# A change to a kernel

A Trainium2 kernel in Tile for eight cores. Each change is traced through the code before it is run; then its result is given, and at the end why.

## The inputs

From the reference program:

~~~python
kernel_name = 'mk_seq_preln_d1_jaxref_r8_9670b2'
~~~

The reference program's inputs, by name, type and shape, before any split over the cores:

~~~text
L0_attn_x: bfloat16 [16, 256, 128]
L0_attn_Wq: bfloat16 [128, 128]
L0_attn_Wk: bfloat16 [128, 128]
L0_attn_Wv: bfloat16 [128, 128]
L0_attn_Wo: bfloat16 [128, 128]
L0_ffn_Wqkv: bfloat16 [6, 128, 3072]
L0_ffn_q_scale: bfloat16 [6, 64]
L0_ffn_k_scale: bfloat16 [6, 64]
L0_ffn_Wo: bfloat16 [6, 1024, 128]
L0_ffn_ln_g: bfloat16 [6, 128]
L0_ffn_ln_b: bfloat16 [6, 128]
L0_ffn_W1: bfloat16 [6, 128, 682]
L0_ffn_b1: bfloat16 [6, 682]
L0_ffn_W2: bfloat16 [6, 341, 128]
L0_ffn_b2: bfloat16 [6, 128]
~~~

## The kernel

This version passes the check below.

~~~python
import contextlib
import math
import ml_dtypes
import numpy as np
from concourse import mybir
from concourse.alu_op_type import AluOpType as Alu
F32 = mybir.dt.float32
BF = mybir.dt.bfloat16
Act = mybir.ActivationFunctionType
AX = mybir.AxisListType
DEPTH = 6
NEG = -1.0e30
def input_shard_spec():
    return {"L0_attn_x": (("core_a", "core_b", "hbm"), None, None)}
def _consts():
    cols = {}
    parts = []
    def add(name, arr):
        a = np.zeros((128, arr.shape[1]), np.float32)
        a[: arr.shape[0]] = arr
        o = sum(p.shape[1] for p in parts)
        cols[name] = (o, arr.shape[1])
        parts.append(a)
    add("ident", np.eye(128))
    add("ones", np.full((128, 128), 1.0 / 128))
    p = np.arange(128)
    E = np.zeros((128, 8, 128))
    Fm = np.zeros((128, 8, 128))
    for c in range(8):
        for half in range(2):
            E[half * 64:(half + 1) * 64, c, 2 * c + half] = 1
            Fm[2 * c + half, c, half * 64:(half + 1) * 64] = 1
    add("E", E.reshape(128, 1024))
    add("F", Fm.reshape(128, 1024))
    e2 = np.zeros((128, 2))
    e2[:64, 0] = 1
    e2[64:, 1] = 1
    add("e2", e2)
    m = np.zeros((128, 2, 4, 2, 32), np.float32)
    a = p % 32
    b = np.arange(32)
    m[:, :, :, 0, :] = np.where(b[None, :] < a[:, None], NEG, 0)[:, None, None]
    m[:, :, :, 1, :] = np.where(b[None, :] > a[:, None], NEG, 0)[:, None, None]
    m[:32, 0, :, 0, :] = NEG
    add("lmask", m.reshape(128, 512))
    tri = np.where(p[None, :] > p[:, None], NEG, 0)
    add("tri", tri)
    return np.concatenate(parts, 1).astype(ml_dtypes.bfloat16), cols
def _rope():
    half = np.arange(0, 64, 2, dtype=np.float64)
    inv = 1.0 / 10000.0 ** (half / 64)
    t = np.arange(256, dtype=np.float64)
    fr = t[:, None] * inv[None, :]
    base = (half + 0.4 * 64) / (1.4 * 64)
    power = (t - 128) / 16
    sc = base[None, :] ** power[:, None]
    cos, sin = np.cos(fr), np.sin(fr)
    out = np.zeros((128, 4, 256), np.float32)
    for which in range(2):
        s = sc if which == 0 else 1.0 / sc
        C = np.concatenate([cos * s, cos * s], 1).T
        S = np.concatenate([-sin * s, sin * s], 1).T
        out[:64, 2 * which] = C
        out[64:, 2 * which] = C
        out[:64, 2 * which + 1] = S
        out[64:, 2 * which + 1] = S
    return out.reshape(128, 1024)
def kernel(tc, ins, outs):
    with contextlib.ExitStack() as es:
        _Kernel(tc, ins, outs, es).run()
CH = [(0, 128), (128, 256), (341, 469), (469, 597), (256, 341), (597, 682)]
LNS = 65536.0
class _Kernel:
    def __init__(self, tc, ins, outs, es):
        self.tc, self.nc, self.ins, self.out = tc, tc.nc, ins, outs[0]
        self.cst = es.enter_context(tc.sbuf_pool(name="cst", bufs=1))
        self.wp = es.enter_context(tc.sbuf_pool(name="wp", bufs=3))
        self.wk = es.enter_context(tc.sbuf_pool(name="wk", bufs=2))
        self.ps = es.enter_context(tc.psum_pool(name="ps", bufs=3))
        self.W = {}
    def bank(self, tag, name, dt=F32):
        bufs = {"u": 3, "s": 3, "o": 2}[tag]
        return self.ps.tile([128, 512 if dt == F32 else 1024], dt, name=name, tag="ps_" + tag, bufs=bufs)
    def C(self, name, rows=128):
        o, n = self.cc[name]
        return self.cb[:rows, o:o + n]
    def pc(self, i, l):
        return self.pcol[:, i, l:l + 1]
    def setup(self):
        nc, ins, cst = self.nc, self.ins, self.cst
        cb_np, self.cc = _consts()
        cdram = nc.inline_tensor(cb_np, name="cbf")
        rdram = nc.inline_tensor(_rope(), name="rope")
        nc.scalar.preload_act_table_set("natural_log_exp_and_others")
        self.xrow = cst.tile([128, 2, 2, 128], BF, name="xrow")
        self.cb = cst.tile([128, cb_np.shape[1]], BF, name="cb")
        self.w0 = cst.tile([128, 4, 128], BF, name="w0")
        nc.sync.dma_start(self.xrow[:, 0], ins["L0_attn_x"][0, :, :].rearrange("(p i) d -> p i d", i=2))
        nc.scalar.dma_start(self.cb[:, 0:256], cdram[:, 0:256])
        for i, n in enumerate(["Wq", "Wk", "Wv", "Wo"]):
            (nc.sync if i % 2 else nc.scalar).dma_start(self.w0[:, i, :], ins["L0_attn_" + n][:, :])
        nc.sync.dma_start(self.xrow[:, 1], ins["L0_attn_x"][1, :, :].rearrange("(p i) d -> p i d", i=2))
        nc.sync.dma_start(self.cb[:, 256:], cdram[:, 256:])
        NR = 128 * 4 + 128 + 128 + 682 + 128
        prow = cst.tile([6, NR], BF, name="prow")
        off = 0
        poff = {}
        for key, src in (("qs", "L0_ffn_q_scale"), ("ks", "L0_ffn_k_scale")):
            poff[key] = off
            for r in range(2):
                nc.gpsimd.dma_start(prow[:, off + 64 * r:off + 64 * r + 64], ins[src][:, :])
            off += 128
            poff[key + "s"] = off
            for r in range(2):
                nc.gpsimd.dma_start(prow[:, off + 64 * r:off + 64 * r + 32], ins[src][:, 32:64])
                nc.gpsimd.dma_start(prow[:, off + 64 * r + 32:off + 64 * r + 64], ins[src][:, 0:32])
            off += 128
        for key, src, n in (("g", "L0_ffn_ln_g", 128), ("b", "L0_ffn_ln_b", 128), ("b1", "L0_ffn_b1", 682),
                            ("b2", "L0_ffn_b2", 128)):
            poff[key] = off
            nc.gpsimd.dma_start(prow[:, off:off + n], ins[src][:, :])
            off += n
        self.prow, self.poff = prow, poff
        self.rope = cst.tile([128, 4, 256], F32, name="rope")
        self.load_layer(0)
        nc.sync.dma_start(self.rope[:], rdram[:, :].rearrange("p (a b) -> p a b", a=4))
        self.load_layer(1)
        self.load_layer(2)
        self.epsb = cst.tile([128, 1], F32, name="epsb")
        nc.vector.memset(self.epsb[:], 1e-5)
        self.kb = cst.tile([128, 2], F32, name="kb")
        nc.vector.memset(self.kb[:, 0:1], 0.5 * math.log(LNS))
        nc.vector.memset(self.kb[:, 1:2], 0.5 * math.log(LNS) + math.log(8.0))
        self.xs = {}
        for b in range(2):
            for k in range(2):
                t = cst.tile([128, 256], BF, name="xs%d%d" % (b, k))
                nc.vector.memset(t[64:128, 0:1], 0.0)
                self.xs[b, k] = t
        self.rk = []
        for b in range(2):
            t = cst.tile([128, 256], BF, name="rk%d" % b)
            nc.vector.memset(t[:], 0.0)
            self.rk.append(t)
        self.x1 = [cst.tile([128, 256], F32, name="x1_%d" % b) for b in range(2)]
        self.sres = [cst.tile([128, 256], F32, name="sres%d" % b) for b in range(2)]
        self.mine = cst.tile([128, 2, 256], BF, name="mine")
        self.every = cst.tile([128, 8, 512], BF, name="every")
        self.w0T = cst.tile([128, 4, 128], BF, name="w0T")
        self.w0p = cst.tile([128, 2, 16, 32], BF, name="w0p")
        nc.vector.memset(self.w0p[:], 0.0)
    def params(self):
        nc = self.nc
        pst = self.bank("s", "pst")
        self.pcol = self.cst.tile([128, 13, 6], F32, name="pcol")
        self.lnb = self.cst.tile([128, 6], BF, name="lnb")
        specs = [("qs", 0, 128), ("qss", 0, 128), ("ks", 0, 128), ("kss", 0, 128), ("g", 0, 128), ("b", 0, 128),
                 ("b2", 0, 128)] + [("b1", a, b) for a, b in CH]
        for i, (k, a, b) in enumerate(specs):
            nc.tensor.matmul(pst[:b - a, i * 6:i * 6 + 6], self.prow[:, self.poff[k] + a:self.poff[k] + b],
                             self.ident[:6, :6], start=True, stop=True)
        nc.vector.tensor_copy(self.pcol[:, 0:11, :], pst[:, 0:66].rearrange("p (a b) -> p a b", b=6))
        nc.vector.tensor_copy(self.pcol[:85, 11:13, :], pst[:85, 66:78].rearrange("p (a b) -> p a b", b=6))
        nc.vector.tensor_copy(self.lnb[:], self.pcol[:, 5, :])
    def load_layer(self, l):
        if l >= DEPTH:
            return
        nc, wp, ins = self.nc, self.wp, self.ins
        w = {}
        w["qkv"] = wp.tile([128, 3072], BF, name="qkv")
        nc.sync.dma_start(w["qkv"][:], ins["L0_ffn_Wqkv"][l, :, :])
        w["o"] = wp.tile([128, 8, 128], BF, name="wo")
        src = ins["L0_ffn_Wo"][l, :, :].rearrange("(g j d) n -> j d g n", g=4, j=4)
        for j in range(4):
            half, k = j // 2, j % 2
            nc.sync.dma_start(w["o"][half * 64:half * 64 + 64, k * 4:k * 4 + 4, :], src[j])
        w["1"] = wp.tile([128, 682], BF, name="w1")
        nc.sync.dma_start(w["1"][:], ins["L0_ffn_W1"][l, :, :])
        w["2"] = wp.tile([128, 3, 128], BF, name="w2")
        nc.sync.dma_start(w["2"][:, 0:2, :], ins["L0_ffn_W2"][l, 0:256, :].rearrange("(c p) n -> p c n", p=128))
        nc.sync.dma_start(w["2"][:85, 2, :], ins["L0_ffn_W2"][l, 256:341, :])
        self.W[l] = w
    def prep_layer(self, l, eng):
        if l >= DEPTH:
            return
        nc, wp, w = self.nc, self.wp, self.W[l]
        w["qkB"] = wp.tile([128, 32, 64], BF, name="qkB", bufs=2)
        qk = w["qkv"][:, 0:2048].rearrange("p (h two d) -> p h two d", two=2, d=32)
        eng.tensor_copy(w["qkB"][:, :, 0:32], qk[:, :, 1, :])
        eng.tensor_copy(w["qkB"][:, :, 32:64], qk[:, :, 0, :])
        w["tab"] = wp.tile([128, 4, 256], BF, name="tab", bufs=2)
        for i in (2, 3, 0, 1):
            eng.tensor_scalar(w["tab"][:, i, :], self.rope[:, i, :], self.pc(i, l), None, Alu.mult)
        w["1g"] = wp.tile([128, 682], BF, name="w1g", bufs=2)
        eng.tensor_scalar(w["1g"][:], w["1"][:], self.pc(4, l), None, Alu.mult)
        pb = self.bank("s", "pb")
        for i, (a, b) in enumerate(CH):
            nc.tensor.matmul(pb[:b - a, i:i + 1], w["1"][:, a:b], self.lnb[:, l:l + 1], start=True, stop=True)
        w["bias"] = wp.tile([128, 6], F32, name="bias")
        nc.vector.tensor_tensor(w["bias"][:, 0:4], pb[:, 0:4], self.pcol[:, 7:11, l], Alu.add)
        nc.vector.tensor_tensor(w["bias"][:85, 4:6], pb[:85, 4:6], self.pcol[:85, 11:13, l], Alu.add)
    def layernorm(self, b, src_b, src_sub, out_dt):
        nc, wk = self.nc, self.wk
        pm = self.bank("s", "pm")
        nc.tensor.matmul(pm[:, 0:256], self.ones, src_b, start=True, stop=True)
        xc = wk.tile([128, 256], out_dt, name="xc%s%d" % ("f" if out_dt == F32 else "b", b))
        nc.vector.tensor_tensor(xc[:], src_sub, pm[:, 0:256], Alu.subtract)
        sq = wk.tile([128, 256], BF, name="lnsq%d" % b)
        nc.vector.tensor_tensor(sq[:], xc[:], xc[:], Alu.mult)
        nc.tensor.matmul(pm[:, 256:512], self.ones, sq[:], start=True, stop=True)
        ve = wk.tile([128, 256], F32, name="ve%d" % b)
        nc.scalar.activation(ve[:], pm[:, 256:512], Act.Ln, bias=self.epsb[:])
        rs = wk.tile([128, 256], out_dt, name="rs%s%d" % ("f" if out_dt == F32 else "b", b))
        nc.scalar.activation(rs[:], ve[:], Act.Exp, scale=-0.5)
        return xc, rs
    def shift(self, b, k):
        nc, xs, s = self.nc, self.xs[b, k], self.sres[b]
        nc.vector.tensor_copy(xs[0:64, :], s[0:64, :])
        nc.vector.tensor_copy(xs[64:128, 1:256], s[64:128, 0:255])
        return xs
    def w0_prep(self):
        nc = self.nc
        pw = self.bank("s", "pw", BF)
        for i in range(4):
            nc.tensor.transpose(pw[:, i * 128:(i + 1) * 128], self.w0[:, i, :], self.ident)
        nc.vector.tensor_copy(self.w0T[:], pw[:, 0:512].rearrange("p (a b) -> p a b", a=4))
        nc.vector.tensor_copy(self.w0p[:, :, :, 0:8], self.w0T[:, 0:2, :].rearrange("p a (h d) -> p a h d", d=8))
    def first(self, b):
        nc, wk, ident = self.nc, self.wk, self.ident
        pxt = self.bank("s", "pxt", BF)
        for i in range(2):
            nc.tensor.transpose(pxt[:, i * 128:(i + 1) * 128], self.xrow[:, b, i, :], ident)
        x0 = wk.tile([128, 256], F32, name="x0_%d" % b, bufs=1)
        xb0 = wk.tile([128, 256], BF, name="xb0_%d" % b, bufs=1)
        pv_ = pxt[:, 0:256].rearrange("p (i q) -> p q i", i=2)
        nc.vector.tensor_copy(xb0[:].rearrange("p (q i) -> p q i", i=2), pv_)
        nc.scalar.copy(x0[:].rearrange("p (q i) -> p q i", i=2), pv_)
        yield 1.0
        xc, rs = self.layernorm(b, xb0[:], x0[:], BF)
        xn = wk.tile([128, 256], BF, name="xn0_%d" % b, bufs=1)
        nc.vector.tensor_tensor(xn[:], xc[:], rs[:], Alu.mult)
        yield 1.5
        if b == 0:
            self.w0_prep()
        qkT = wk.tile([128, 2, 4, 256], BF, name="qkT%d" % b, bufs=1, tag="kt%d" % b)
        for g2 in range(2):
            for which in range(2):
                pq = self.bank("u", "pq")
                for k in range(2):
                    g = g2 * 2 + k
                    nc.tensor.matmul(pq[:, k * 256:(k + 1) * 256],
                                     self.w0p[:, which, 4 * g:4 * g + 4, :].rearrange("p a b -> p (a b)"), xn[:],
                                     start=True, stop=True)
                dst = qkT[:, which, 2 * g2:2 * g2 + 2, :].rearrange("p a b -> p (a b)")
                if which == 0:
                    nc.scalar.activation(dst, pq[:], Act.Copy, scale=1.0 / math.sqrt(8.0))
                else:
                    nc.vector.tensor_copy(dst, pq[:])
            yield 1.0
        v9 = wk.tile([128, 2, 16, 9], BF, name="v9_%d" % b, bufs=1)
        nc.gpsimd.memset(v9[:], 1.0)
        pvv = self.bank("u", "pvv")
        for t in range(2):
            nc.tensor.matmul(pvv[:, t * 128:(t + 1) * 128], xn[:, t * 128:(t + 1) * 128], self.w0T[:, 2, :],
                             start=True, stop=True)
        nc.vector.tensor_copy(v9[:, :, :, 0:8], pvv[:, 0:256].rearrange("p (t h d) -> p t h d", t=2, d=8))
        yield 0.5
        po = self.bank("o", "po0")
        nmx = wk.tile([128, 16, 3], F32, name="nmx%d" % b, bufs=1)
        nm1 = wk.tile([128, 16], F32, name="nm1_%d" % b, bufs=1)
        S, P = {}, {}
        def scores(h):
            s = S[h] = self.bank("u", "s0")
            g, j = h // 4, h % 4
            r = slice(32 * j, 32 * j + 8)
            tri2 = self.C("tri").unsqueeze(1).to_broadcast([128, 2, 128])
            nc.tensor.matmul(s[:, 0:512].rearrange("p (a b) -> p a b", b=256)[:, :, 0:128], self.ident, tri2, start=True,
                             stop=False, skip_group_check=True)
            nc.tensor.matmul(s[:, 0:128], qkT[r, 0, g, 0:128], qkT[r, 1, g, 0:128], start=False, stop=False,
                             skip_group_check=True)
            nc.tensor.matmul(s[:, 128:384], qkT[r, 0, g, 128:256], qkT[r, 1, g, 0:256], start=False, stop=True,
                             skip_group_check=True)
            nc.vector.tensor_reduce(nmx[:, h, :], s[:, 0:384].rearrange("p (a b) -> p a b", a=3), AX.X, Alu.max,
                                    negate=True)
            nc.vector.tensor_tensor(nm1[:, h:h + 1], nmx[:, h, 1:2], nmx[:, h, 2:3], Alu.min)
        def soft(h):
            if h % 2 == 0:
                P[h // 2] = wk.tile([128, 1024], BF, name="P0_%d" % b, tag="P%d" % b)[:, 0:768].rearrange("p (a b) -> p a b", a=2)
            p = P[h // 2]
            s = S.pop(h)
            nc.scalar.activation(p[:, h % 2, 0:128], s[:, 0:128], Act.Exp, bias=nmx[:, h, 0:1])
            nc.scalar.activation(p[:, h % 2, 128:384], s[:, 128:384], Act.Exp, bias=nm1[:, h:h + 1])
        def pv(hp):
            p = P.pop(hp)
            ptp = self.bank("s", "ptp", BF)
            for i in range(6):
                nc.tensor.transpose(ptp[:, i * 128:(i + 1) * 128], p[:, i // 3, (i % 3) * 128:(i % 3 + 1) * 128],
                                    ident)
            pt = wk.tile([128, 1280], BF, name="pt0_%d" % b, tag="PT%d" % b)[:, 0:768].rearrange("p (a b) -> p a b", a=2)
            dst = pt.rearrange("p a b -> p (a b)")
            if hp % 3 == 2:
                nc.scalar.copy(dst, ptp[:, 0:768])
            else:
                nc.vector.tensor_copy(dst, ptp[:, 0:768])
            for k in range(2):
                h = 2 * hp + k
                o0 = po[:, h * 9:h * 9 + 9]
                o1 = po[:, 144 + h * 9:144 + h * 9 + 9]
                nc.tensor.matmul(o0, pt[:, k, 0:128], v9[:, 0, h, :], start=True, stop=True)
                nc.tensor.matmul(o1, pt[:, k, 128:256], v9[:, 0, h, :], start=True, stop=False)
                nc.tensor.matmul(o1, pt[:, k, 256:384], v9[:, 1, h, :], start=False, stop=True)
        for h in range(16 + 4):
            if h < 16:
                scores(h)
            if 2 <= h < 18:
                soft(h - 2)
            if h >= 4 and h % 2 == 0 and h - 4 < 16:
                pv((h - 4) // 2)
            yield 1.0
        aT = wk.tile([128, 256], BF, name="aT%d" % b, bufs=1)
        pat = self.bank("s", "pat", BF)
        rd = wk.tile([128, 2, 16], F32, name="rd0_%d" % b, bufs=1)
        pov = po[:, 0:288].rearrange("p (t h d) -> p t h d", t=2, d=9)
        nc.vector.reciprocal(rd[:], pov[:, :, :, 8])
        ar = wk.tile([128, 2, 16, 8], BF, name="ar0_%d" % b, bufs=1)
        for t in range(2):
            nc.vector.tensor_tensor(ar[:, t], pov[:, t, :, 0:8], rd[:, t].unsqueeze(2).to_broadcast([128, 16, 8]),
                                    Alu.mult)
            nc.tensor.transpose(pat[:, t * 128:(t + 1) * 128], ar[:, t].rearrange("p h d -> p (h d)"), ident)
        nc.vector.tensor_copy(aT[:], pat[:, 0:256])
        yield 1.0
        py0 = self.bank("s", "py0")
        nc.tensor.matmul(py0[:, 0:256], self.w0T[:, 3, :], aT[:], start=True, stop=True)
        x1 = self.x1[b]
        nc.vector.tensor_tensor(x1[:], x0[:], py0[:, 0:256], Alu.add)
        nc.vector.tensor_copy(xb0[:], x1[:])
        yield 1.0
        xc, rs = self.layernorm(b, xb0[:], x1[:], F32)
        nc.vector.tensor_tensor(self.sres[b][:], xc[:], rs[:], Alu.mult)
        yield 1.0
    def layer(self, b, l):
        nc, wk, ident, w = self.nc, self.wk, self.ident, self.W[l]
        qkv, qkB, tab = w["qkv"], w["qkB"], w["tab"]
        xs = self.shift(b, 0)
        yield 0.5
        kt = wk.tile([128, 8, 256], BF, name="kt%d" % b, bufs=1, tag="kt%d" % b)
        kh = kt
        qt = wk.tile([128, 8, 256], BF, name="qt%d" % b, bufs=1)
        sq = {}
        def unit(which, c):
            base = 1024 * which + c * 128
            p = self.bank("u", "pAB")
            nc.tensor.matmul(p[:, 0:256], qkv[:, base:base + 128], xs[:], start=True, stop=True)
            nc.tensor.matmul(p[:, 256:512], qkB[:, which * 16 + 2 * c:which * 16 + 2 * c + 2, :].rearrange(
                "p a b -> p (a b)"), xs[:], start=True, stop=True)
            if c % 2:
                ab = wk.tile([128, 512], BF, name="ab%d" % b, bufs=3)
                nc.scalar.copy(ab[:], p[:])
            else:
                ab = p
            if c % 4 == 0:
                sq[which, c // 4] = wk.tile([128, 4, 256], BF, name="sq%d" % b)
            nc.scalar.activation(sq[which, c // 4][:, c % 4, :], p[:, 0:256], Act.Square)
            u = wk.tile([128, 512], BF, name="u%d" % b, bufs=3)
            nc.vector.tensor_tensor(u[:], ab[:], tab[:, 2 * which:2 * which + 2, :].rearrange("p a b -> p (a b)"),
                                    Alu.mult)
            nc.gpsimd.tensor_tensor((qt if which == 0 else kt)[:, c, :], u[:, 0:256], u[:, 256:512], Alu.add)
        for c in range(8):
            unit(1, c)
            yield 0.8
            if c == 3:
                pss = self.bank("s", "pssk")
            if c % 4 == 3:
                for k in range(c - 3, c + 1):
                    nc.tensor.matmul(pss[:, 0:256], self.C("E")[:, k * 128:(k + 1) * 128], sq[1, k // 4][:, k % 4, :],
                                     start=(k == 0), stop=(k == 7))
        ssk = wk.tile([16, 256], F32, name="ssk%d" % b, bufs=1)
        nc.vector.tensor_scalar(ssk[:], pss[:16, 0:256], 1e-24, None, Alu.max)
        lnk = wk.tile([16, 256], F32, name="lnk%d" % b, bufs=1)
        nc.scalar.activation(lnk[:], ssk[:], Act.Ln, scale=LNS)
        rk = self.rk[b]
        nc.scalar.activation(rk[:16, :], lnk[:], Act.Exp, scale=-0.5, bias=self.kb[:16, 0:1])
        yield 0.8
        v4 = wk.tile([128, 8, 256], BF, name="v4_%d" % b, bufs=1)
        wv = qkv[:, 2048:3072].rearrange("p (g j d) -> p j g d", g=4, j=4)
        def values(w2):
            pv = self.bank("u", "pv4")
            for wi in range(2):
                for j in range(4):
                    wd = 2 * w2 + wi
                    nc.tensor.matmul(pv[32 * j:32 * j + 32, wi * 256:wi * 256 + 256],
                                     xs[:, 32 * wd:32 * wd + 32], wv[:, j], start=True, stop=True)
            nc.scalar.copy(v4[:, 2 * w2:2 * w2 + 2, :].rearrange("p a b -> p (a b)"), pv[:])
        def khat(c2):
            pr = self.bank("u", "pr")
            for k in range(2):
                c = 2 * c2 + k
                nc.tensor.matmul(pr[:, k * 256:(k + 1) * 256], self.C("F")[:, c * 128:(c + 1) * 128], rk[:],
                                 start=True, stop=True)
            v = lambda t: t[:, 2 * c2:2 * c2 + 2, :].rearrange("p a b -> p (a b)")
            nc.vector.tensor_tensor(v(kh), v(kt), pr[:], Alu.mult)
        rq = wk.tile([128, 2, 2, 8], F32, name="rq%d" % b, bufs=1)
        def rqn(gp):
            pq = self.bank("s", "pssq")
            pqv = pq[:, 0:16].rearrange("p (h a) -> p h a", h=2)
            for c in range(4):
                for t in range(2):
                    nc.tensor.matmul(pqv[:, :, t * 4 + c], sq[0, gp][:, c, t * 128:(t + 1) * 128], self.C("e2"),
                                     start=True, stop=True)
            ssq = wk.tile([128, 16], F32, name="ssq%d" % b)
            nc.vector.tensor_scalar(ssq[:], pq[:, 0:16], 1e-24, None, Alu.max)
            lnq = wk.tile([128, 16], F32, name="lnq%d" % b)
            nc.scalar.activation(lnq[:], ssq[:], Act.Ln, scale=LNS)
            nc.scalar.activation(rq[:, gp].rearrange("p a b -> p (a b)"), lnq[:], Act.Exp, scale=-0.5,
                                 bias=self.kb[:, 1:2])
        Ps, Pns, PTs, Ss = {}, {}, {}, {}
        def s1(gp, half):
            pS = self.bank("s", "pS")
            nc.tensor.matmul(pS[:], ident, self.C("lmask"), start=True, stop=False, skip_group_check=True)
            hp = slice(64 * half, 64 * half + 64)
            for wd in range(8):
                t, gq = wd // 4, wd % 4
                for c4 in range(4):
                    c = 4 * gp + c4
                    col = (t * 4 + c4) * 64
                    o = slice(32 * gq, 32 * gq + 32)
                    lo = 32 if wd == 0 else 0
                    nc.tensor.matmul(pS[o, col + lo:col + 64], qt[hp, c, 32 * wd:32 * wd + 32],
                                     kh[hp, c, 32 * wd - 32 + lo:32 * wd + 32], start=False, stop=False,
                                     skip_group_check=True)
            nm = wk.tile([128, 8], BF, name="nm%d" % b)
            nc.vector.tensor_reduce(nm[:], pS[:].rearrange("p (a b) -> p a b", b=64), AX.X, Alu.max, negate=True)
            Ss[gp, half] = pS, nm
        def s2(gp, half):
            pS, nm = Ss.pop((gp, half))
            if half == 0:
                Ps[gp] = wk.tile([128, 1024], BF, name="P%d" % b, tag="P%d" % b)[:].rearrange("p (x a h b) -> p x a h b", x=2, a=8, h=2)
            P = Ps[gp]
            nc.tensor.matmul(pS[:], ident, nm[:].unsqueeze(2).to_broadcast([128, 8, 64]), start=False, stop=True,
                             skip_group_check=True)
            sc = wk.tile([128, 8, 64], BF, name="sc%d" % b)
            nc.vector.tensor_tensor(sc[:], pS[:].rearrange("p (a k) -> p a k", k=64),
                                    rq[:, gp, half, :].unsqueeze(2).to_broadcast([128, 8, 64]), Alu.mult)
            nc.scalar.activation(P[:, :, :, half, :].rearrange("p x a b -> p a x b"),
                                 sc[:].rearrange("p a (x b) -> p a x b", x=2), Act.Exp)
        def norm(gp):
            P = Ps.pop(gp)
            den = wk.tile([128, 16], F32, name="den%d" % b)
            P3 = P.rearrange("p x a h b -> p x (a h) b")
            nc.vector.tensor_reduce(den[:], P3.rearrange("p x a b -> p a x b"), AX.XY, Alu.add)
            rden = wk.tile([128, 16], F32, name="rden%d" % b)
            nc.vector.reciprocal(rden[:], den[:])
            Pn = wk.tile([128, 2, 16, 32], BF, name="Pn%d" % b)
            for x_ in range(2):
                nc.gpsimd.tensor_tensor(Pn[:, x_], P3[:, x_], rden[:].unsqueeze(2).to_broadcast([128, 16, 32]),
                                        Alu.mult)
            Pns[gp] = Pn
        def trans(gp):
            Pn = Pns.pop(gp)
            pT = self.bank("s", "pT", BF)
            PT = wk.tile([128, 1280], BF, name="PT%d" % b, tag="PT%d" % b)
            for x_ in range(2):
                for t in range(2):
                    for gh in range(2):
                        a = (t * 2 + gh) * 4
                        o = gh * 512 + (1 - x_) * 256 + t * 128
                        nc.tensor.transpose(pT[:, o:o + 128], Pn[:, x_, a:a + 4, :].rearrange("p a b -> p (a b)"),
                                            ident)
            nc.vector.tensor_copy(PT[:, 0:1024], pT[:])
            PTs[gp] = PT
        OT = wk.tile([128, 2, 4, 256], BF, name="OT%d" % b, bufs=1)
        def pvs(gp):
            PT = PTs.pop(gp)
            pO = [self.bank("o", "pO%d" % k) for k in range(2)]
            for gh in range(2):
                g = 2 * gp + gh
                for wd in range(8):
                    for j in range(4):
                        r = slice(32 * j, 32 * j + 32)
                        st = v4[r, wd, g * 64:g * 64 + 64]
                        po = pO[j % 2][64 * (j // 2):64 * (j // 2) + 64, gh * 256:(gh + 1) * 256]
                        base = gh * 512 + 32 * wd
                        if wd == 7:
                            mv = PT[r, base:base + 32]
                            o_ = po[:, 32 * wd:32 * wd + 32]
                        else:
                            mv = PT[r, base:base + 576].rearrange("p (a k) -> p a k", k=288)[:, :, 0:32]
                            o_ = po[:, 32 * wd:32 * wd + 64].rearrange("p (a k) -> p a k", a=2)
                        nc.tensor.matmul(o_, st, mv, start=(wd == 0 and gh == 0), stop=(wd == 7),
                                         skip_group_check=True)
            for k in range(2):
                nc.scalar.copy(OT[:, k, 2 * gp:2 * gp + 2, :].rearrange("p a b -> p (a b)"), pO[k][:])
        for i in range(4):
            values(i)
            yield 0.5
        for c in range(4):
            unit(0, c)
            if c % 2:
                khat(c // 2)
            yield 1.0
        rqn(0)
        for c in range(4, 8):
            unit(0, c)
            if c % 2:
                khat(c // 2)
            else:
                s1(0, c // 2 - 2)
            yield 1.0
            if c == 5:
                s2(0, 0)
        s2(0, 1)
        rqn(1)
        yield 1.0
        s1(1, 0)
        norm(0)
        yield 1.5
        s1(1, 1)
        s2(1, 0)
        yield 1.5
        s2(1, 1)
        trans(0)
        yield 1.5
        norm(1)
        pvs(0)
        yield 1.5
        py = self.bank("s", "py")
        trans(1)
        for i in range(4):
            nc.tensor.matmul(py[:, 0:256], w["o"][:, (i // 2) * 4 + i % 2, :], OT[:, i // 2, i % 2, :], start=(i == 0), stop=False)
        yield 1.0
        pvs(1)
        yield 1.5
        for i in range(4):
            nc.tensor.matmul(py[:, 0:256], w["o"][:, (i // 2) * 4 + 2 + i % 2, :], OT[:, i // 2, 2 + i % 2, :], start=False, stop=(i == 3))
        sres = self.sres[b]
        nc.vector.tensor_tensor(sres[:], sres[:], py[:, 0:256], Alu.add)
        x2 = self.shift(b, 1)
        yield 1.0
        xc, rs = self.layernorm(b, x2[:], x2[:], BF)
        xn = wk.tile([128, 256], BF, name="xn%d" % b, bufs=1)
        nc.vector.tensor_tensor(xn[:], xc[:], rs[:], Alu.mult)
        yield 1.0
        hid = wk.tile([128, 3, 256], BF, name="hid%d" % b, bufs=1)
        pags, ges = [], []
        for i, (ia, ig) in enumerate(((0, 2), (1, 3), (4, 5))):
            (a0, a1), (g0, g1) = CH[ia], CH[ig]
            n = a1 - a0
            pag = self.bank("u", "pag")
            nc.tensor.matmul(pag[:n, 256:512], w["1g"][:, g0:g1], xn[:], start=True, stop=True)
            nc.tensor.matmul(pag[:n, 0:256], w["1g"][:, a0:a1], xn[:], start=True, stop=True)
            ge = wk.tile([128, 256], BF, name="ge%d" % b, bufs=3)
            nc.scalar.activation(ge[:n], pag[:n, 256:512], Act.Gelu, bias=w["bias"][:n, ig:ig + 1])
            nc.vector.scalar_tensor_tensor(hid[:n, i, :], pag[:n, 0:256], w["bias"][:n, ia:ia + 1], ge[:n], Alu.add,
                                           Alu.mult)
        nc.scalar.preload_act_table_set("natural_log_exp_and_others")
        yield 1.5
        pf = self.bank("s", "pf")
        for i, n in enumerate((128, 128, 85)):
            nc.tensor.matmul(pf[:, 0:256], w["2"][:n, i, :], hid[:n, i, :], start=(i == 0), stop=(i == 2))
        nc.vector.scalar_tensor_tensor(sres[:], pf[:, 0:256], self.pc(6, l), sres[:], Alu.add, Alu.add)
        if b == 1:
            self.load_layer(l + 3)
            self.prep_layer(l + 2, nc.gpsimd)
        yield 1.0
    def last(self, b):
        nc, wk = self.nc, self.wk
        fin = wk.tile([128, 2, 128], BF, name="fin%d" % b, bufs=1)
        tv = lambda t: t[:].rearrange("p (q i) -> p i q", i=2)
        nc.vector.tensor_tensor(fin[:], tv(self.x1[b]), tv(self.sres[b]), Alu.add)
        pfin = self.bank("s", "pfin", BF)
        for i in range(2):
            nc.tensor.transpose(pfin[:, i * 128:(i + 1) * 128], fin[:, i, :], self.ident)
        nc.vector.tensor_copy(self.mine[:, b, :], pfin[:, 0:256])
        yield 1.0
    def stream(self, b):
        yield from self.first(b)
        for l in range(DEPTH):
            yield from self.layer(b, l)
        yield from self.last(b)
    def run(self):
        nc, tc = self.nc, self.tc
        self.setup()
        self.ident, self.ones = self.C("ident"), self.C("ones")
        def extra(g):
            first = True
            n = 0
            for c in g:
                yield c
                n += 1
                if n == 8:
                    self.params()
                    self.prep_layer(0, nc.vector)
                    self.prep_layer(1, nc.gpsimd)
        streams = [extra(self.stream(0)), self.stream(1)]
        t = [0.0, OFFSET]
        with tc.manual_schedule(engines=MANUAL):
            while streams[0] is not None or streams[1] is not None:
                b = min((i for i in range(2) if streams[i] is not None), key=lambda i: t[i])
                try:
                    t[b] += next(streams[b])
                except StopIteration:
                    streams[b] = None
        every = self.every
        with tc.collective(replica_groups=[list(range(8))], shared_outs=[every[:]], sems=1) as col:
            (recv,) = col.sems
            col.remote_dma_broadcast_einops(every[:], self.mine[:].rearrange("p a b -> p (a b)"), remote_sem=recv,
                                            repeat="R p f -> S p R f")
            col.wait_inc(recv, 16, acquire=[every[:]])
        for b in range(2):
            (nc.sync if b else nc.scalar).dma_start(
                self.out[:, :, :].rearrange("(r s) (p i) d -> s p r (i d)", s=2, i=2)[b],
                every[:, :, b * 256:(b + 1) * 256])
OFFSET = 22.0
MANUAL = {mybir.EngineType.Activation}
~~~

## The check

Each version is built for the chip and then run in the instruction-level simulator with its race detector on. The run must end, and the outputs must be finite and agree with the reference within bounds. A version can fail by a data race, a semaphore race, a deadlock, NaN or inf, wrong values, a read of memory that it has not written, or a refusal by the build. The simulator fills memory that was never written with NaN and refuses most reads of bytes that still belong to an earlier tile. Tile gives a tile its slot at its first write; tiles of one tag take their slots in the order in which the code first writes them, while other ready work may be reordered; a deadlock over slots is found when the kernel is built.

## Change 1, to the kernel above

~~~diff
--- before.py
+++ after.py
@@ -78,9 +78,18 @@
         self.wk = es.enter_context(tc.sbuf_pool(name="wk", bufs=2))
         self.ps = es.enter_context(tc.psum_pool(name="ps", bufs=3))
         self.W = {}
+        self.last_tab = None
     def bank(self, tag, name, dt=F32):
         bufs = {"u": 3, "s": 3, "o": 2}[tag]
         return self.ps.tile([128, 512 if dt == F32 else 1024], dt, name=name, tag="ps_" + tag, bufs=bufs)
+    def tab_op(self, ins):
+        if self.last_tab is not None:
+            self.tc.add_manual_dep(ins.ins, self.last_tab.ins.name, mybir.DependencyInfo(
+                mybir.DependencyClass.NoSync, mybir.DependencyReason.DATA), reason="table order")
+        self.last_tab = ins
+        return ins
+    def act(self, *a, **k):
+        return self.tab_op(self.nc.scalar.activation(*a, **k))
     def C(self, name, rows=128):
         o, n = self.cc[name]
         return self.cb[:rows, o:o + n]
@@ -91,7 +100,7 @@
         cb_np, self.cc = _consts()
         cdram = nc.inline_tensor(cb_np, name="cbf")
         rdram = nc.inline_tensor(_rope(), name="rope")
-        nc.scalar.preload_act_table_set("natural_log_exp_and_others")
+        self.tab_op(nc.scalar.preload_act_table_set("natural_log_exp_and_others"))
         self.xrow = cst.tile([128, 2, 2, 128], BF, name="xrow")
         self.cb = cst.tile([128, cb_np.shape[1]], BF, name="cb")
         self.w0 = cst.tile([128, 4, 128], BF, name="w0")
@@ -139,7 +148,7 @@
                 self.xs[b, k] = t
         self.rk = []
         for b in range(2):
-            t = cst.tile([128, 256], BF, name="rk%d" % b)
+            t = cst.tile([128, 2, 256], BF, name="rk%d" % b)
             nc.vector.memset(t[:], 0.0)
             self.rk.append(t)
         self.x1 = [cst.tile([128, 256], F32, name="x1_%d" % b) for b in range(2)]
@@ -209,9 +218,9 @@
         nc.vector.tensor_tensor(sq[:], xc[:], xc[:], Alu.mult)
         nc.tensor.matmul(pm[:, 256:512], self.ones, sq[:], start=True, stop=True)
         ve = wk.tile([128, 256], F32, name="ve%d" % b)
-        nc.scalar.activation(ve[:], pm[:, 256:512], Act.Ln, bias=self.epsb[:])
+        self.act(ve[:], pm[:, 256:512], Act.Ln, bias=self.epsb[:])
         rs = wk.tile([128, 256], out_dt, name="rs%s%d" % ("f" if out_dt == F32 else "b", b))
-        nc.scalar.activation(rs[:], ve[:], Act.Exp, scale=-0.5)
+        self.act(rs[:], ve[:], Act.Exp, scale=-0.5)
         return xc, rs
     def shift(self, b, k):
         nc, xs, s = self.nc, self.xs[b, k], self.sres[b]
@@ -288,8 +297,8 @@
                 P[h // 2] = wk.tile([128, 1024], BF, name="P0_%d" % b, tag="P%d" % b)[:, 0:768].rearrange("p (a b) -> p a b", a=2)
             p = P[h // 2]
             s = S.pop(h)
-            nc.scalar.activation(p[:, h % 2, 0:128], s[:, 0:128], Act.Exp, bias=nmx[:, h, 0:1])
-            nc.scalar.activation(p[:, h % 2, 128:384], s[:, 128:384], Act.Exp, bias=nm1[:, h:h + 1])
+            self.act(p[:, h % 2, 0:128], s[:, 0:128], Act.Exp, bias=nmx[:, h, 0:1])
+            self.act(p[:, h % 2, 128:384], s[:, 128:384], Act.Exp, bias=nm1[:, h:h + 1])
         def pv(hp):
             p = P.pop(hp)
             ptp = self.bank("s", "ptp", BF)
@@ -365,22 +374,17 @@
             nc.vector.tensor_tensor(u[:], ab[:], tab[:, 2 * which:2 * which + 2, :].rearrange("p a b -> p (a b)"),
                                     Alu.mult)
             nc.gpsimd.tensor_tensor((qt if which == 0 else kt)[:, c, :], u[:, 0:256], u[:, 256:512], Alu.add)
-        for c in range(8):
-            unit(1, c)
-            yield 0.8
-            if c == 3:
-                pss = self.bank("s", "pssk")
-            if c % 4 == 3:
-                for k in range(c - 3, c + 1):
-                    nc.tensor.matmul(pss[:, 0:256], self.C("E")[:, k * 128:(k + 1) * 128], sq[1, k // 4][:, k % 4, :],
-                                     start=(k == 0), stop=(k == 7))
-        ssk = wk.tile([16, 256], F32, name="ssk%d" % b, bufs=1)
-        nc.vector.tensor_scalar(ssk[:], pss[:16, 0:256], 1e-24, None, Alu.max)
-        lnk = wk.tile([16, 256], F32, name="lnk%d" % b, bufs=1)
-        nc.scalar.activation(lnk[:], ssk[:], Act.Ln, scale=LNS)
         rk = self.rk[b]
-        nc.scalar.activation(rk[:16, :], lnk[:], Act.Exp, scale=-0.5, bias=self.kb[:16, 0:1])
-        yield 0.8
+        def rkn(gp):
+            pss = self.bank("s", "pssk")
+            for k in range(4 * gp, 4 * gp + 4):
+                nc.tensor.matmul(pss[:, 0:256], self.C("E")[:, k % 4 * 128:(k % 4 + 1) * 128], sq[1, gp][:, k % 4, :],
+                                 start=(k % 4 == 0), stop=(k % 4 == 3))
+            ssk = wk.tile([8, 256], F32, name="ssk%d" % b)
+            nc.vector.tensor_scalar(ssk[:], pss[:8, 0:256], 1e-24, None, Alu.max)
+            lnk = wk.tile([8, 256], F32, name="lnk%d" % b)
+            self.act(lnk[:], ssk[:], Act.Ln, scale=LNS)
+            self.act(rk[:8, gp, :], lnk[:], Act.Exp, scale=-0.5, bias=self.kb[:8, 0:1])
         v4 = wk.tile([128, 8, 256], BF, name="v4_%d" % b, bufs=1)
         wv = qkv[:, 2048:3072].rearrange("p (g j d) -> p j g d", g=4, j=4)
         def values(w2):
@@ -395,7 +399,7 @@
             pr = self.bank("u", "pr")
             for k in range(2):
                 c = 2 * c2 + k
-                nc.tensor.matmul(pr[:, k * 256:(k + 1) * 256], self.C("F")[:, c * 128:(c + 1) * 128], rk[:],
+                nc.tensor.matmul(pr[:, k * 256:(k + 1) * 256], self.C("F")[:, c % 4 * 128:(c % 4 + 1) * 128], rk[:, c // 4, :],
                                  start=True, stop=True)
             v = lambda t: t[:, 2 * c2:2 * c2 + 2, :].rearrange("p a b -> p (a b)")
             nc.vector.tensor_tensor(v(kh), v(kt), pr[:], Alu.mult)
@@ -410,8 +414,8 @@
             ssq = wk.tile([128, 16], F32, name="ssq%d" % b)
             nc.vector.tensor_scalar(ssq[:], pq[:, 0:16], 1e-24, None, Alu.max)
             lnq = wk.tile([128, 16], F32, name="lnq%d" % b)
-            nc.scalar.activation(lnq[:], ssq[:], Act.Ln, scale=LNS)
-            nc.scalar.activation(rq[:, gp].rearrange("p a b -> p (a b)"), lnq[:], Act.Exp, scale=-0.5,
+            self.act(lnq[:], ssq[:], Act.Ln, scale=LNS)
+            self.act(rq[:, gp].rearrange("p a b -> p (a b)"), lnq[:], Act.Exp, scale=-0.5,
                                  bias=self.kb[:, 1:2])
         Ps, Pns, PTs, Ss = {}, {}, {}, {}
         def s1(gp, half):
@@ -441,20 +445,19 @@
             sc = wk.tile([128, 8, 64], BF, name="sc%d" % b)
             nc.vector.tensor_tensor(sc[:], pS[:].rearrange("p (a k) -> p a k", k=64),
                                     rq[:, gp, half, :].unsqueeze(2).to_broadcast([128, 8, 64]), Alu.mult)
-            nc.scalar.activation(P[:, :, :, half, :].rearrange("p x a b -> p a x b"),
+            self.act(P[:, :, :, half, :].rearrange("p x a b -> p a x b"),
                                  sc[:].rearrange("p a (x b) -> p a x b", x=2), Act.Exp)
-        def norm(gp):
-            P = Ps.pop(gp)
-            den = wk.tile([128, 16], F32, name="den%d" % b)
-            P3 = P.rearrange("p x a h b -> p x (a h) b")
-            nc.vector.tensor_reduce(den[:], P3.rearrange("p x a b -> p a x b"), AX.XY, Alu.add)
-            rden = wk.tile([128, 16], F32, name="rden%d" % b)
+        def norm(gp, half, eng):
+            P = Ps[gp]
+            if half == 0:
+                Pns[gp] = wk.tile([128, 2, 8, 2, 32], BF, name="Pn%d" % b)
+            den = wk.tile([128, 8], F32, name="den%d" % b)
+            nc.vector.tensor_reduce(den[:], P[:, :, :, half, :].rearrange("p x a b -> p a x b"), AX.XY, Alu.add)
+            rden = wk.tile([128, 8], F32, name="rden%d" % b)
             nc.vector.reciprocal(rden[:], den[:])
-            Pn = wk.tile([128, 2, 16, 32], BF, name="Pn%d" % b)
-            for x_ in range(2):
-                nc.gpsimd.tensor_tensor(Pn[:, x_], P3[:, x_], rden[:].unsqueeze(2).to_broadcast([128, 16, 32]),
-                                        Alu.mult)
-            Pns[gp] = Pn
+            eng.tensor_tensor(Pns[gp][:, :, :, half, :].rearrange("p x a b -> p a x b"),
+                              P[:, :, :, half, :].rearrange("p x a b -> p a x b"),
+                              rden[:].unsqueeze(2).unsqueeze(3).to_broadcast([128, 8, 2, 32]), Alu.mult)
         def trans(gp):
             Pn = Pns.pop(gp)
             pT = self.bank("s", "pT", BF)
@@ -462,9 +465,9 @@
             for x_ in range(2):
                 for t in range(2):
                     for gh in range(2):
-                        a = (t * 2 + gh) * 4
+                        a = (t * 2 + gh) * 2
                         o = gh * 512 + (1 - x_) * 256 + t * 128
-                        nc.tensor.transpose(pT[:, o:o + 128], Pn[:, x_, a:a + 4, :].rearrange("p a b -> p (a b)"),
+                        nc.tensor.transpose(pT[:, o:o + 128], Pn[:, x_, a:a + 2, :, :].rearrange("p a h b -> p (a h b)"),
                                             ident)
             nc.vector.tensor_copy(PT[:, 0:1024], pT[:])
             PTs[gp] = PT
@@ -490,46 +493,68 @@
                                          skip_group_check=True)
             for k in range(2):
                 nc.scalar.copy(OT[:, k, 2 * gp:2 * gp + 2, :].rearrange("p a b -> p (a b)"), pO[k][:])
-        for i in range(4):
-            values(i)
-            yield 0.5
+        for c in range(4):
+            unit(1, c)
+            yield 1.0
         for c in range(4):
             unit(0, c)
-            if c % 2:
-                khat(c // 2)
+            if c == 1:
+                rkn(0)
             yield 1.0
         rqn(0)
-        for c in range(4, 8):
-            unit(0, c)
-            if c % 2:
-                khat(c // 2)
-            else:
-                s1(0, c // 2 - 2)
-            yield 1.0
-            if c == 5:
-                s2(0, 0)
+        khat(0)
+        unit(1, 4)
+        yield 1.0
+        khat(1)
+        unit(1, 5)
+        yield 1.0
+        s1(0, 0)
+        unit(1, 6)
+        yield 1.0
+        s1(0, 1)
+        s2(0, 0)
+        unit(1, 7)
+        yield 1.0
         s2(0, 1)
+        norm(0, 0, nc.gpsimd)
+        unit(0, 4)
+        yield 1.0
+        norm(0, 1, nc.gpsimd)
+        rkn(1)
+        unit(0, 5)
+        yield 1.0
+        values(0)
+        unit(0, 6)
+        yield 1.0
+        values(1)
+        trans(0)
+        unit(0, 7)
+        yield 1.0
+        khat(2)
         rqn(1)
+        khat(3)
         yield 1.0
         s1(1, 0)
-        norm(0)
-        yield 1.5
         s1(1, 1)
+        values(2)
+        yield 1.0
         s2(1, 0)
-        yield 1.5
+        values(3)
+        yield 1.0
         s2(1, 1)
-        trans(0)
-        yield 1.5
-        norm(1)
+        norm(1, 0, nc.gpsimd)
+        yield 1.0
         pvs(0)
-        yield 1.5
+        yield 1.0
+        norm(1, 1, nc.vector)
         py = self.bank("s", "py")
+        yield 1.0
         trans(1)
         for i in range(4):
             nc.tensor.matmul(py[:, 0:256], w["o"][:, (i // 2) * 4 + i % 2, :], OT[:, i // 2, i % 2, :], start=(i == 0), stop=False)
         yield 1.0
         pvs(1)
-        yield 1.5
+        yield 1.0
         for i in range(4):
             nc.tensor.matmul(py[:, 0:256], w["o"][:, (i // 2) * 4 + 2 + i % 2, :], OT[:, i // 2, 2 + i % 2, :], start=False, stop=(i == 3))
         sres = self.sres[b]
@@ -549,10 +574,10 @@
             nc.tensor.matmul(pag[:n, 256:512], w["1g"][:, g0:g1], xn[:], start=True, stop=True)
             nc.tensor.matmul(pag[:n, 0:256], w["1g"][:, a0:a1], xn[:], start=True, stop=True)
             ge = wk.tile([128, 256], BF, name="ge%d" % b, bufs=3)
-            nc.scalar.activation(ge[:n], pag[:n, 256:512], Act.Gelu, bias=w["bias"][:n, ig:ig + 1])
+            self.act(ge[:n], pag[:n, 256:512], Act.Gelu, bias=w["bias"][:n, ig:ig + 1])
             nc.vector.scalar_tensor_tensor(hid[:n, i, :], pag[:n, 0:256], w["bias"][:n, ia:ia + 1], ge[:n], Alu.add,
                                            Alu.mult)
-        nc.scalar.preload_act_table_set("natural_log_exp_and_others")
+        self.tab_op(nc.scalar.preload_act_table_set("natural_log_exp_and_others"))
         yield 1.5
         pf = self.bank("s", "pf")
         for i, n in enumerate((128, 128, 85)):
@@ -593,7 +618,7 @@
                     self.prep_layer(1, nc.gpsimd)
         streams = [extra(self.stream(0)), self.stream(1)]
         t = [0.0, OFFSET]
-        with tc.manual_schedule(engines=MANUAL):
+        if True:
             while streams[0] is not None or streams[1] is not None:
                 b = min((i for i in range(2) if streams[i] is not None), key=lambda i: t[i])
                 try:
@@ -611,4 +636,3 @@
                 self.out[:, :, :].rearrange("(r s) (p i) d -> s p r (i d)", s=2, i=2)[b],
                 every[:, :, b * 256:(b + 1) * 256])
 OFFSET = 22.0
-MANUAL = {mybir.EngineType.Activation}
~~~

### Trace

1. Hunks in order.
 - `tab_op`/`act` add a NoSync edge from each table-using ACT instruction to the previous one. The preloads, Ln, Exp and Gelu go through them.
 - `rk` becomes [128,2,256], one half per group of four chunks.
 - `rkn(gp)` replaces the 8-chunk key norm; `ssk`/`lnk` become [8,256] with two slots.
 - `khat` indexes `E`/`F` columns and `rk` by `c % 4` and `c // 4`.
 - `norm` is split per half with an engine argument; `Pn` is [128,2,8,2,32]; `trans` steps `a` by 2.
 - The layer's emission order is rewritten, which touches tags `ps_s`, `ps_u`, `ps_o`, `sq`, `P`, `Pn`.
 - `manual_schedule` is removed.

2. Table chain. `add_manual_dep(ins.ins, self.last_tab.ins.name, ...)` names the new instruction first and the older second, so the edge leads from a later instruction to an earlier one. All edges follow emission order, so the chain alone has no cycle. Reload after Gelu: `self.tab_op(nc.scalar.preload_act_table_set(...))` is chained after three Gelus and before the next Ln or Exp, so freeing the ACT order cannot slip an Exp between Gelu and the preload. Copy and Square stay outside the chain; the Trainium skill (ScalarE: Activation LUTs) says copy and similar cheap functions appear in every set. That `preload_act_table_set` returns an object with `.ins` is not printed.

3. Key norm indices. For gp=1, k=4: `E` columns `0:128` put chunk 4's halves in output rows 0 and 1; k=7 gives rows 6 and 7. `start=(k % 4 == 0)`, `stop=(k % 4 == 3)` frame four matmuls in a bank of their own. `pss[:8]` is written, and `rk[:8, gp, :]` gets rows 0..7. `khat` for c=5 uses F block 1, rows 2 and 3, with `rk[:, 1, :]`: chunk 5's norm. Rows 8..127 of both halves are zeros from `nc.vector.memset(t[:], 0.0)`. No unwritten byte reaches the PE.

4. Order of key use. `rkn(0)` is emitted after `unit(0,1)`, when `sq[1,0]` is complete. `khat(0)`, `khat(1)` cover chunks 0..3 before `s1(0,0)`, which reads c=0..3. `rkn(1)` follows `unit(1,7)`; `khat(2)`, `khat(3)` precede `s1(1,0)`. `rqn(1)` follows `unit(0,7)`; `s2(1,0)` reads `rq[:,1]` later. All four `values` come before `pvs(0)`, which reads `v4` for wd 0..7. Every read has an earlier writer.

5. `sq` has two slots. Their order is sq[1,0], sq[0,0], sq[1,1], sq[0,1]. The third needs `rkn(0)` done; the fourth needs `rqn(0)`. Both are emitted before those writes. Closed.

6. Norm. `P[:, :, :, half, :]` is [128,2,8,32], permuted to a,x,b; the XY reduce gives [128,8]. `rden` broadcasts to [128,8,2,32]. Output and inputs are SBUF, so GpSimd touches no PSUM. For gp=0, both `s2` calls precede `norm(0,0)`; both halves of `Pn` are written before `trans`. In `trans`, t=1, gh=1: a=6, and `a:a+2` with h and b spans 2·2·32=128, equal to the old a=12 of 16. Layout is unchanged.

7. Stream clock. `first` lasts 28, so stream 0's layer 0 starts at 28. Stream 1 starts at 22, writes `po0` from 31, and last reads it in the segment at 47. Question: can stream 0's `pvs(0)`, which needs both of the two `ps_o` slots, be emitted while stream 1 holds `po0`? Offsets: shift 0.5, four units, four units, then segments at 36.5 through 47.5; `pvs(0)` is at 48.5. That is after 47, so the `po0` accessors are emitted first. Had it come earlier, `py` would have waited on `pvs(0)` with stream 1's `ptp` behind it. The margin is 1.5, and it closes.

8. `ps_s`, three slots. A layer now lasts 29. Held over yields: one `pS` after `s1(0,0)` (offset 10.5), two after `s1(1,1)` (17.5), and `py` from 22.5 to 24.5. Stream 1 layer 0 begins at 50, stream 0 layer 1 at 57. At 67.5 stream 0 emits `s1(0,0)` and stream 1 emits `s1(1,0)` and `s1(1,1)`: three live. At 68.5 `min` takes stream 0 first, so `s1(0,1)` wants a fourth slot before `s2(1,0)` is emitted.
 Is this a cycle? `s2(0,0)` on the earlier `pS` needs only that bank, its `nm`, `rq` from `rqn(0)`, and an `sc` slot. The `sc` slot is freed by an earlier Exp. The last reader of `pS` is the DVE multiply, not a chained Exp. None of these waits on `s1(0,1)`: this matmul is not its tile's first write, and that tile comes before the one of `s1(0,1)` in tag order. The slot comes free. Closed, provided ready work passes a blocked write, as stated.

9. Can the ACT chain close a cycle through a bank? A blocked `pm` would stall its Ln and every later Exp. The banks' holders are released by `sc` multiplies, whose slots need the Exp two `s2` calls before, already emitted. `py` is released by a DVE add after `pvs(1)`, which needs `trans(1)`, unchained copies and earlier Exps. At the 24.5/17.5 tie, `py` plus two `pS` make three, which fits.

10. `ps_u`. Stream 1's scores hold at most two slots at each yield, and the third circulates. `pAB` is freed by Square, copy and DVE, unchained; `pr` by DVE after an earlier `rk` Exp. Along the chain, `soft` waits only for earlier members. Likely no cycle.

11. Space. Bytes per partition: `cst` 36008 (including `cb` 5892, `every` 8192, `rk` 2048), `wp` 46060, `wk` 63968 per stream, so 127936. The sum is 210004. Usable is about 208 KiB = 212992 by the Trainium skill (SBUF — State Buffer). Padding to 32 bytes adds roughly 300. About 2.6 KiB remains, so it fits, narrowly. PSUM stays 3+3+2=8 banks.

12. Freed scheduling on ACT: data edges, bank exclusion and semaphores come from Tile; the added edges order only one engine. GpSimd norm after earlier GpSimd adds is covered by generated waits.

13. Weighing: no index error, early read or proven cycle was found. The riskiest access is the fourth `pS` at 68.5, closed by `s2(0,0)` being free to run and release its bank. Remaining doubts are the narrow space margin and a slot deadlock. The forecast is a pass.

Verdict before the run: it passes the check (chance of passing: 77 in 100).

### Result

The version passed the check.

## Why change 1 passed

A near version produced NaN or inf:

~~~text
concourse.bass_interp.WorkerFailure: Worker process crashed during simulation: 1 (exit code 1), 2 (exit code 1), 3 (exit code 1), 4 (exit code 1), 5 (exit code 1), 6 (exit code 1), 7 (exit code 1), 8 (exit code 1)
Worker 1 raised bass_rust.NonfiniteError: dt.bfloat16@sc0_1305_set:[[512, 128], [1, 512]]_acted has 534 nonfinite elements, 0.8148193359375%
(The other workers' errors are in this exception's `raised`, and on stderr.)
~~~

From that version to this one:

~~~diff
--- before.py
+++ after.py
@@ -379,5 +379,5 @@
             pss = self.bank("s", "pssk")
             for k in range(4 * gp, 4 * gp + 4):
-                nc.tensor.matmul(pss[:, 0:256], self.C("E")[:, k * 128:(k + 1) * 128], sq[1, gp][:, k % 4, :],
+                nc.tensor.matmul(pss[:, 0:256], self.C("E")[:, k % 4 * 128:(k % 4 + 1) * 128], sq[1, gp][:, k % 4, :],
                                  start=(k % 4 == 0), stop=(k % 4 == 3))
             ssk = wk.tile([8, 256], F32, name="ssk%d" % b)
~~~

The near version breaks in the key norm, now taken in two groups of four chunks. `_consts` sets `E[half * 64:(half + 1) * 64, c, 2 * c + half] = 1`, so block c of `E` sends its sums to rows 2c and 2c+1. `rkn` keeps only `pss[:8, 0:256]`, and `khat` picks rows with `F` block `c % 4` from `rk[:, c // 4, :]`. So the second group must use `E` blocks 0 to 3, which `self.C("E")[:, k % 4 * 128:(k % 4 + 1) * 128]` ensures.

The near version used `k * 128`. For gp=1 the sums landed in rows 8 to 15, and rows 0 to 7 held written zeros. The clamp makes them 1e-24. With scale `LNS`, exponent -0.5 and bias `0.5 * math.log(LNS)`, `rk` becomes about 1e12 instead of 1/|k|, and `khat` multiplies chunks 4 to 7 by it.

`nm` holds the negated row maximum in BF. At that size its rounding can leave a positive remainder far beyond the range of Exp once `s2` adds it, and Exp of `sc` overflows there. The message agrees: `sc0_1305_set` "_acted" has 534 nonfinite elements of 65536, close to one in half of the 128 × 8 rows of 64, as rounding about half of the maxima down would give. It names `sc` but not this path. The rule is the code's own indexing.

On a chip. No chip run of this version is shown, and a pass in the simulator leaves that open.

The trace in hindsight. The forecast was right. Step 3 decided it: k=4 gives rows 0 and 1, k=7 rows 6 and 7, matching `pss[:8]` and `F` block 1 for c=5, exactly the line in which the near version differs.

Step 1 is false in "`khat` indexes `E`/`F` columns": `khat` reads only `F`; `E` is read in `rkn`.

Steps 7 and 11 recount correctly: 48.5 against 47, and 210004 bytes of about 208 KiB.

The pass settles the doubts about space and slot deadlock for this build. Step 8 rested on ready work passing a blocked write. Its list of banks held over yields leaves out the `pS` of `s1(0,1)` after offset 11.5 and the one `pS` still held after 18.5; neither raises the peak of four wanted at 68.5. Step 2 left `.ins` of the preload unprinted, and the Trainium skill (ScalarE: Activation LUTs) names copy, not Square, as present in every set. Step 13 ranked the fourth `pS` riskiest rather than the `E` block.

To carry over. When a reduction over selector blocks is split into groups whose results are read from the same low rows, check that the selector that writes the rows, the slice that keeps them and the selector that reads them back all use the group-local index.
